# A change to a kernel

A Trainium2 kernel in Tile. Each change is traced through the code before it is run; then its result is given, and at the end why.

## The reference

~~~python
import numpy as np
import jax
import jax.numpy as jnp
def _softmax(x, axis=-1):
    return jax.nn.softmax(x, axis=axis)
def _gelu(x):
    return jax.nn.gelu(x, approximate=True)
def _silu(x):
    return jax.nn.silu(x)
def _sigmoid(x):
    return jax.nn.sigmoid(x)
def _layernorm(x, axis=-1, eps=1e-05):
    m = jnp.mean(x, axis=axis, keepdims=True)
    v = jnp.var(x, axis=axis, keepdims=True)
    return (x - m) / jnp.sqrt(v + eps)
def _scatter_add(tgt, idx, src, axis=0):
    return tgt.at[idx].add(src)
def _segment_sum(src, seg, n):
    return jax.ops.segment_sum(src, seg, n)
kernel_name = 'mk_gnn_ffn_d1_gnn_r8_3a3d5f'
def setup_inputs(seed: int=0):
    np.random.seed(seed)
    _w = jnp.asarray
    def _rec_inputs():
        import jax
        import jax.numpy as jnp
        _gk = jax.random.key(seed)
        x = -0.0003713 + 1 * jax.random.normal(jax.random.fold_in(_gk, 1), (6250, 256), jnp.float32)
        _s = jax.random.randint(jax.random.fold_in(_gk, 2), (50000,), 0, 6250, jnp.int32)
        _d = jax.random.randint(jax.random.fold_in(_gk, 3), (50000,), 0, 6250, jnp.int32)
        _loop = jnp.arange(6250, dtype=jnp.int32)
        src = jnp.concatenate([_s, _d, _loop])
        dst = jnp.concatenate([_d, _s, _loop])
        _o = jnp.argsort(dst, stable=True)
        src = src[_o]
        dst = dst[_o]
        return (x, src, dst)
    x, src, dst = _rec_inputs()
    def _L0_gnn_setup():
        import jax, jax.numpy as jnp
        import numpy as np
        N_NODES = 6250
        N_EDGES = 200000
        IN_FEATS = 256
        N_HIDDEN = 256
        key = jax.random.key(seed)
        k1, k2, k3, k4 = jax.random.split(key, 4)
        features = jax.random.normal(k1, (N_NODES, IN_FEATS), dtype=jnp.float32)
        edge_src = jax.random.randint(k2, (N_EDGES,), 0, N_NODES, dtype=jnp.int32)
        edge_dst = jax.random.randint(k3, (N_EDGES,), 0, N_NODES, dtype=jnp.int32)
        W = jax.random.normal(k4, (IN_FEATS, N_HIDDEN), dtype=jnp.float32) * (1.0 / np.sqrt(IN_FEATS))
        b = jnp.zeros((N_HIDDEN,), dtype=jnp.float32)
        return {'features': features, 'edge_src': edge_src, 'edge_dst': edge_dst, 'W': W, 'b': b}
    _L0_gnn_all = _L0_gnn_setup()
    _L0_gnn_in = {k: v for k, v in _L0_gnn_all.items() if k in ('W', 'b')}
    del _L0_gnn_all
    def _L0_ffn_setup():
        import jax, jax.numpy as jnp
        import numpy as np
        TOP_K = 2
        LN_EPS = 1e-05
        key = jax.random.key(seed)
        ks = jax.random.split(key, 8)
        B, S, D, E, H = (16, 1024, 256, 8, 1024)
        x = jax.random.normal(ks[0], (B, S, D), dtype=jnp.float32)
        Wr = jax.random.normal(ks[1], (D, E), dtype=jnp.float32) * 0.1
        br = jnp.zeros((E,), dtype=jnp.float32)
        ln_g = jnp.ones((E, D), dtype=jnp.float32)
        ln_b = jnp.zeros((E, D), dtype=jnp.float32)
        W1 = jax.random.normal(ks[2], (E, D, H), dtype=jnp.float32) * (1.0 / np.sqrt(D))
        b1 = jnp.zeros((E, H), dtype=jnp.float32)
        W2 = jax.random.normal(ks[3], (E, H, D), dtype=jnp.float32) * (1.0 / np.sqrt(H))
        b2 = jnp.zeros((E, D), dtype=jnp.float32)
        return {'x': x, 'Wr': Wr, 'br': br, 'ln_g': ln_g, 'ln_b': ln_b, 'W1': W1, 'b1': b1, 'W2': W2, 'b2': b2}
    _L0_ffn_all = _L0_ffn_setup()
    _L0_ffn_in = {k: v for k, v in _L0_ffn_all.items() if k in ('Wr', 'br', 'ln_g', 'ln_b', 'W1', 'b1', 'W2', 'b2')}
    del _L0_ffn_all
    return {'x': x, 'src': src, 'dst': dst, 'L0_gnn_W': _L0_gnn_in['W'], 'L0_gnn_b': _L0_gnn_in['b'], 'L0_ffn_Wr': _L0_ffn_in['Wr'], 'L0_ffn_br': _L0_ffn_in['br'], 'L0_ffn_ln_g': _L0_ffn_in['ln_g'], 'L0_ffn_ln_b': _L0_ffn_in['ln_b'], 'L0_ffn_W1': _L0_ffn_in['W1'], 'L0_ffn_b1': _L0_ffn_in['b1'], 'L0_ffn_W2': _L0_ffn_in['W2'], 'L0_ffn_b2': _L0_ffn_in['b2']}
def reference(x, src, dst, L0_gnn_W, L0_gnn_b, L0_ffn_Wr, L0_ffn_br, L0_ffn_ln_g, L0_ffn_ln_b, L0_ffn_W1, L0_ffn_b1, L0_ffn_W2, L0_ffn_b2):
    import jax
    import jax.numpy as jnp
    def _L0_gnn_ref(features, edge_src, edge_dst, W, b):
        import jax, jax.numpy as jnp
        import numpy as np
        N_NODES = 6250
        N_EDGES = 200000
        IN_FEATS = 256
        N_HIDDEN = 256
        ones = jnp.ones(edge_src.shape[0], dtype=features.dtype)
        out_deg = jax.ops.segment_sum(ones, edge_src, num_segments=N_NODES)
        in_deg = jax.ops.segment_sum(ones, edge_dst, num_segments=N_NODES)
        norm_src = jax.lax.rsqrt(jnp.maximum(out_deg, 1.0))
        norm_dst = jax.lax.rsqrt(jnp.maximum(in_deg, 1.0))
        xw = features @ W
        msg = xw[edge_src] * norm_src[edge_src][:, None]
        agg = jax.ops.segment_sum(msg, edge_dst, num_segments=N_NODES)
        h = agg * norm_dst[:, None] + b
        return jax.nn.relu(h)
    def _L0_ffn_ref(x, Wr, br, ln_g, ln_b, W1, b1, W2, b2):
        import jax, jax.numpy as jnp
        import numpy as np
        TOP_K = 2
        LN_EPS = 1e-05
        B, S, D = x.shape
        N = B * S
        xt = x.reshape(N, D)
        logits = xt @ Wr + br
        probs = jax.nn.softmax(logits, axis=-1)
        top_p, top_idx = jax.lax.top_k(probs, TOP_K)
        weights = top_p / top_p.sum(axis=-1, keepdims=True)
        mu = xt.mean(axis=-1, keepdims=True)
        var = ((xt - mu) ** 2).mean(axis=-1, keepdims=True)
        xn = (xt - mu) * jax.lax.rsqrt(var + LN_EPS)
        xe = xn[None, :, :] * ln_g[:, None, :] + ln_b[:, None, :]
        h = jax.nn.gelu(jnp.einsum('end,edh->enh', xe, W1) + b1[:, None, :], approximate=False)
        y = jnp.einsum('enh,ehd->end', h, W2) + b2[:, None, :]
        y_tok = jnp.transpose(y, (1, 0, 2))
        sel = jnp.take_along_axis(y_tok, top_idx[:, :, None], axis=1)
        out = (weights[:, :, None] * sel).sum(axis=1)
        return out.reshape(B, S, D)
    x = x + _L0_gnn_ref(_layernorm(x, axis=-1), src, dst, L0_gnn_W, L0_gnn_b)
    x = x + _L0_ffn_ref(_layernorm(x, axis=-1)[None], L0_ffn_Wr, L0_ffn_br, L0_ffn_ln_g, L0_ffn_ln_b, L0_ffn_W1, L0_ffn_b1, L0_ffn_W2, L0_ffn_b2)[0]
    return x
_drawn_inputs = setup_inputs
def setup_inputs(seed=0):
    import zlib
    import numpy as np
    out = dict(_drawn_inputs(seed))
    spreads = {'L0_gnn_b': (0.0, 0.1),
     'L0_ffn_br': (0.0, 0.1),
     'L0_ffn_ln_g': (1.0, 0.2),
     'L0_ffn_ln_b': (0.0, 0.1),
     'L0_ffn_b1': (0.0, 0.1),
     'L0_ffn_b2': (0.0, 0.1)}
    factors = {}
    for name, (base, spread) in spreads.items():
        noise = np.random.default_rng([zlib.crc32(name.encode()), seed]).standard_normal(out[name].shape)
        drawn = base * np.exp(spread * noise) if base else spread * noise
        out[name] = jnp.asarray(drawn.astype(out[name].dtype))
    for name, factor in factors.items():
        out[name] = (out[name] * factor).astype(out[name].dtype)
    return out
~~~

## The kernel

This version passes the check below. Parts that the changes do not touch are left out, as marked.

~~~python
from contextlib import ExitStack
import concourse.bass as bass
import concourse.tile as tile
from concourse import mybir
from concourse._compat import with_exitstack
from concourse.masks import make_identity
F32 = mybir.dt.float32
BF16 = mybir.dt.bfloat16
I32 = mybir.dt.int32
AF = mybir.ActivationFunctionType
ALU = mybir.AluOpType
AX = mybir.AxisListType
PSUM = bass.MemoryType.PSUM
DRAM = bass.MemoryType.DRAM
P = 128
EPS = 1e-5
@with_exitstack
def gnn_then_moe(
    ctx: ExitStack,
    tc: tile.TileContext,
    x: bass.AP,
    src: bass.AP,
    dst: bass.AP,
    gnn_w: bass.AP,
    gnn_b: bass.AP,
    wr: bass.AP,
    br: bass.AP,
    wcat: bass.AP,
    b2: bass.AP,
    out: bass.AP,
):
    nc = tc.nc
    N, D = x.shape
    NE = src.shape[0]
    E = wr.shape[1]
    KD = D // P
    WROW = wcat.shape[1]
    H = (WROW - 2 * KD) * P // (KD * P + D + 1)
    HC = H // P
    NT = -(-N // P)
    NPAD = NT * P
    LASTROWS = N - (NT - 1) * P
    GT = 7
    NG = NT // GT
    assert NT % GT == 0
# ... lines 46 to 56 stand in the diff
    GC = 32
    TB = 256
    SB = TB // P
    NB = (2 * N + E * (TB - 1)) // TB
    GS = (9, 8, 8, 8, 7, 5, 4)
    assert sum(GS) == NT
    GMAX = max(GS)
    STEPN = BE * N / NE
    STEPN = int(STEPN * 16) / 16
    SLACK = 48.0
    CLOSE = []
    for t in range(NT):
        CLOSE.append(min(NBE - 1, max(0, -int(-((t + 1) * P + SLACK) // STEPN) - 1)))
    CLOSE[NT - 1] = NBE - 1
    for t in range(NT):
        for b in range(CLOSE[t] + 1, NBE):
            assert STEPN * b - SLACK >= (t + 1) * P or t == NT - 1
    SURE = []
    for g in range(len(GS)):
        n = min(N, P * sum(GS[: g + 1]))
        SURE.append(max(0, (2 * n - E * (TB - 1)) // TB))
    SURE[-1] = NB
    STEPS = [k - (SURE[g - 1] if g else 0) for g, k in enumerate(SURE)]
    MMAX = max(STEPS)
    CAPR = -(-N // TB) * TB + TB
    BLANK = E * CAPR
    GONE = BLANK + TB
    NXS = GONE + 2 * P
    XW = D + 4
    OW2 = KD * H
    OB1 = OW2 + HC * D
    OG = OB1 + HC
    OB = OG + KD
    assert WROW == OB + KD
    dram = ctx.enter_context(tc.tile_pool(name="dram", bufs=1, space=DRAM))
    const = ctx.enter_context(tc.tile_pool(name="const", bufs=1))
    route = ctx.enter_context(tc.tile_pool(name="route", bufs=1))
    ytab = dram.tile([NPAD, NPC * D], BF16, name="ytab")
    stray = dram.tile([NPAD + P, D], F32, name="stray")
    xs = dram.tile([NXS, XW], F32, name="xs")
    wr_sb = const.tile([P, KD, E], F32, name="wr_sb")
    gw_sb = const.tile([P, KD, D], F32, name="gw_sb")
    gb_sb = const.tile([P, D], F32, name="gb_sb")
    br_sb = const.tile([P, E], F32, name="br_sb")
    b2_sb = const.tile([E, D], F32, name="b2_sb")
    split = LASTROWS // 32 * 32
    edges = ctx.enter_context(tc.tile_pool(name="edges", bufs=1))
    accpool = ctx.enter_context(tc.tile_pool(name="acc", bufs=1))
    hist_stack = ExitStack()
    hl = hist_stack.enter_context(tc.tile_pool(name="hl", bufs=1, side="right"))
    accT = accpool.tile([P, KD, NPAD], F32, name="accT")
    nd = route.tile([P, NT], F32, name="nd")
    deg_in = route.tile([P, NT], F32, name="deg_in")
    def inv_sqrt(pool, v, n, tag, bias=None):
        sd = pool.tile([P, n], F32, tag=tag + "_sd", name=tag + "_sd")
        if bias is None:
            nc.scalar.activation(sd, v, AF.Sqrt)
        else:
            nc.scalar.activation(sd, v, AF.Sqrt, bias=bias)
        rs = pool.tile([P, n], F32, tag=tag + "_rs", name=tag + "_rs")
        nc.vector.reciprocal(rs, sd)
        return rs
    def stats(pool, mv, v):
        st = pool.tile([P, 6], F32, tag="bnst", name="bnst")
        nc.vector.bn_stats(st, v)
        nc.vector.bn_aggr(mv, st)
# ... lines 123 to 132 stand in the diff
    relT = edges.tile([P, NCOL], BF16, name="relT")
    win_i = edges.tile([1, NBE], I32, name="win_i")
# ... lines 135 to 169 stand in the diff
        for g in range(NG):
            t0, t1 = g * GT, min((g + 1) * GT, NT - 1)
            nc.sync.dma_start(
                xres[:, t0:t1, :],
                x[t0 * P : t1 * P, :].rearrange("(t p) d -> p t d", p=P),
            )
        for r0, r1 in ((0, split), (split, LASTROWS)):
# ... lines 177 to 222 stand in the diff
        order = const.tile([P, E], F32, name="order")
        nc.gpsimd.iota(order, pattern=[[-1, E]], base=E, channel_multiplier=0,
                       allow_small_or_imprecise_dtypes=True)
        first_row = const.tile([P, E], F32, name="first_row")
        nc.gpsimd.iota(first_row, pattern=[[CAPR, E]], base=0, channel_multiplier=0,
                       allow_small_or_imprecise_dtypes=True)
# ... lines 229 to 358 stand in the diff
            name="slp", bufs=1, space=PSUM
        ) as slp:
            before = sl.tile([P, P], F32, name="before")
            nc.gpsimd.memset(before, 1.0)
            nc.gpsimd.affine_select(
                out=before, in_=before, compare_op=ALU.is_gt, fill=0.0, base=0,
                pattern=[[-1, P]], channel_multiplier=1,
            )
            dump = sl.tile([P, 1], F32, name="dump")
            nc.vector.tensor_scalar(dump, pcol, float(NPAD), None, op0=ALU.add)
            flats = stray.rearrange("(p r) c -> p (r c)", p=P)
            width = (NPAD + P) // P * D
            for c0 in range(0, width, 6400):
# ... lines 372 to 389 stand in the diff
                dcol = sl.tile([P, 1], F32, name="dcol")
                nc.vector.tensor_copy(dcol, mine[:, bass.ds(c, 1)])
                raw = sl.tile([P, NPC * D], BF16, name="raw")
                nc.gpsimd.indirect_dma_start(
                    out=raw, out_offset=None, in_=ytab,
                    in_offset=bass.IndirectOffsetOnAxis(ap=scol, axis=0),
                )
                whole = sl.tile([P, D], F32, name="whole")
                nc.vector.tensor_tensor(whole, raw[:, :D], raw[:, D : 2 * D], ALU.add)
                nc.vector.tensor_tensor(whole, whole, raw[:, 2 * D :], ALU.add)
                dT = slp.tile([P, P], F32, name="dT")
                nc.tensor.transpose(dT, dcol.to_broadcast([P, P]), ident)
                same = sl.tile([P, P], F32, name="same")
                nc.vector.scalar_tensor_tensor(
                    same, dT, dcol, ones, op0=ALU.is_equal, op1=ALU.mult
                )
                earlier = sl.tile([P, P], F32, name="earlier")
                dup = sl.tile([P, 1], F32, name="dup")
                nc.vector.scalar_tensor_tensor(
                    earlier, dT, dcol, before, op0=ALU.is_equal, op1=ALU.mult,
                    accum_out=dup,
                )
                first = sl.tile([P, 1], F32, name="first")
                nc.vector.tensor_scalar(first, dup, 0.0, None, op0=ALU.is_equal)
                keep = sl.tile([P, 1], F32, name="keep")
                nc.vector.scalar_tensor_tensor(
                    keep, dcol, 0.0, first, op0=ALU.is_ge, op1=ALU.mult
                )
                to = sl.tile([P, 1], F32, name="to")
                nc.vector.tensor_tensor(to, dcol, dump, ALU.subtract)
                nc.vector.tensor_tensor(to, to, keep, ALU.mult)
                to_i = sl.tile([P, 1], I32, name="to_i")
                nc.vector.tensor_tensor(to_i, to, dump, ALU.add)
                ps = slp.tile([P, D], F32, name="ps")
                nc.tensor.matmul(ps, same, whole, start=True, stop=True)
                sums = sl.tile([P, D], F32, name="sums")
                nc.scalar.copy(sums, ps)
                nc.gpsimd.indirect_dma_start(
                    out=stray,
                    out_offset=bass.IndirectOffsetOnAxis(ap=to_i, axis=0),
                    in_=sums, in_offset=None, compute_op=ALU.add,
                )
            for t in range(NT):
                back = sl.tile([P, D], F32, tag="back", name="back")
                nc.sync.dma_start(back, stray[t * P : (t + 1) * P, :])
                for k in range(KD):
                    ptb = slp.tile([P, P], F32, tag="ptb", name="ptb")
                    nc.tensor.transpose(ptb, back[:, k * P : (k + 1) * P], ident)
                    nc.vector.tensor_copy(accT[:, k, t * P : (t + 1) * P], ptb)
    early_stack.close()
    def ordered(engine, ap, top, before):
        loads, (v,) = nc.values_load_multi_w_load_instructions(
            ap, engines=(engine,), min_val=0, max_val=top,
            skip_runtime_bounds_check_because="made from counts that stay in range",
            bass_reorder=False,
        )
        if before is not None:
            for ins in loads:
                tc.add_manual_dep(
                    ins.ins, before.ins.name,
# ... lines 450 to 455 left out
    msgp = ctx.enter_context(tc.tile_pool(name="msg", bufs=3 * CE))
    selp = ctx.enter_context(tc.tile_pool(name="sel", bufs=3))
    mps = ctx.enter_context(tc.tile_pool(name="mps", bufs=2, space=PSUM))
    s3 = ctx.enter_context(tc.tile_pool(name="s3", bufs=2))
    sa = ctx.enter_context(tc.tile_pool(name="sa", bufs=1, space=PSUM))
    r = ctx.enter_context(tc.tile_pool(name="r", bufs=1))
# ... lines 462 to 469 left out
    def tile_sums(t, i, n, x2, mv1):
        x_t = s3.tile([P, D], F32, tag="x_t", name="x_t")
        if t < NT - 1:
            nc.sync.dma_start(x_t, x[t * P : (t + 1) * P, :])
        else:
            nc.vector.memset(x_t, 0.0)
            for r0, r1 in ((0, split), (split, LASTROWS)):
                nc.sync.dma_start(x_t[r0:r1, :], x[t * P + r0 : t * P + r1, :])
        pw = psum("pa")[:, :D]
        for k in range(KD):
            nc.tensor.matmul(
                pw, accT[:, k, t * P : (t + 1) * P], gw_sb[:, k, :],
                start=(k == 0), stop=(k == KD - 1),
            )
        h = s3.tile([P, D], F32, tag="h", name="h")
        nc.vector.scalar_tensor_tensor(
            h, pw, nd[:, t : t + 1], gb_sb, op0=ALU.mult, op1=ALU.add
# ... lines 487 to 490 left out
        stats(s3, mv1[:, i, :], x2[:, i, :])
    def running(bufs, first, n):
        a, d, i = first, 1, 0
        while d < n:
            b = bufs[i % 2]
# ... lines 496 to 499 left out
    def route_group(g, t0, n, x2, mv1):
        last_group = g == len(GS) - 1
        has_last = t0 + n == NT
        rs1 = inv_sqrt(s3, mv1[:, :n, 1], n, "l1", eps)
        rowt = s3.tile([P, GMAX, XW], F32, tag="rowt", name="rowt")
        mv2 = s3.tile([P, GMAX, 2], F32, tag="mv2", name="mv2")
        logits = r.tile([P, n, E], F32, tag="logits", name="logits")
        for i in range(n):
            nc.vector.tensor_scalar(
                rowt[:, i, :D], x2[:, i, :], mv1[:, i, 0:1], rs1[:, i : i + 1],
                op0=ALU.subtract, op1=ALU.mult,
            )
            stats(s3, mv2[:, i, :], rowt[:, i, :D])
            pt = psum("pb").rearrange("p (k q) -> p k q", q=P)
            for k in range(KD):
                nc.tensor.transpose(pt[:, k, :], rowt[:, i, k * P : (k + 1) * P], ident)
            xtT = s3.tile([P, KD, P], F32, tag="xtT", name="xtT")
# ... lines 517 to 528 left out
        for i in range(n):
            nc.scalar.activation(
                rowt[:, i, :D], rowt[:, i, :D], AF.Identity,
                bias=shift[:, i : i + 1], scale=rs2[:, i : i + 1],
# ... lines 533 to 589 left out
        base = small("base", E)
# ... lines 591 to 639 left out
        if m:
# ... lines 641 to 652 left out
            upto = running([small(f"upto{i}", E) for i in range(2)], ready, E)
# ... lines 654 to 694 left out
            nc.vector.tensor_scalar(
                some, some, -float(P), float(E * P), op0=ALU.mult, op1=ALU.add
            )
            wrow_i = s3.tile([1, MMAX], I32, tag="wrow_i", name="wrow_i")
# ... lines 699 to 702 left out
        nc.vector.tensor_tensor(
            wfull, hot[:, :n, :], rowt[:, :n, D + 1 : D + 2].to_broadcast([P, n, E]), ALU.mult
        )
        nc.vector.tensor_tensor(
            w2nd, hot[:, n:, :], rowt[:, :n, D + 2 : D + 3].to_broadcast([P, n, E]), ALU.mult
        )
        nc.vector.tensor_tensor(wfull, wfull, w2nd, ALU.add)
        for i in range(n):
            t = t0 + i
            pt = psum("pb")[:E, :P]
            nc.tensor.transpose(pt, wfull[:, i, :], ident)
            wT = s3.tile([E, P], F32, tag="wT", name="wT")
            nc.scalar.copy(wT, pt)
            pb = psum("pa")[:, :D]
            nc.tensor.matmul(pb, wT, b2_sb, start=True, stop=True)
            keep = s3.tile([P, D], F32, tag="keep", name="keep")
            nc.vector.tensor_tensor(keep, pb, x2[:, i, :], ALU.add)
            if t < NT - 1:
                parts = ((0, P),)
            else:
                parts = ((0, split), (split, LASTROWS))
            for r0, r1 in parts:
                d = nc.sync.dma_start(out[t * P + r0 : t * P + r1, :], keep[r0:r1, :])
                for o in adds:
                    tc.declare_no_dep(d.ins, o.ins, reason="rows of other tokens")
                bases.append(d)
        return steps
    def expert_step(steps, i):
        m, code, row_i, wrow_i = steps
        w = wgt.tile([P, WROW], F32, tag="w", name="w")
        wv = ordered(
            mybir.EngineType.SP, wrow_i[0:1, i : i + 1], (E - 1) * P, state["w_prev"]
        )
        state["w_prev"] = nc.sync.dma_start(w, wcat[bass.ds(wv, P), :])
        xin = fin.tile([P, SB, XW], F32, tag="xin", name="xin")
        rv = ordered(
            mybir.EngineType.SP, row_i[0:1, i : i + 1], BLANK, state["w_prev"]
# ... lines 740 to 745 left out
        to = fin.tile([P, SB], F32, tag="to", name="to")
        nc.vector.scalar_tensor_tensor(
            to, xin[:, :, D], 0.0, dump_out, op0=ALU.is_equal, op1=ALU.mult
        )
        to_i = fin.tile([P, SB], I32, tag="to_i", name="to_i")
        nc.vector.scalar_tensor_tensor(
            to_i, xin[:, :, D], -1.0, to, op0=ALU.add, op1=ALU.add
        )
        gate = fin.tile([P, SB], F32, tag="gate", name="gate")
        is1 = fin.tile([P, SB], F32, tag="is1", name="is1")
        nc.vector.tensor_tensor(gate, xin[:, :, D + 1], xin[:, :, D + 2], ALU.subtract)
        nc.vector.scalar_tensor_tensor(
            is1, xin[:, :, D + 3], code[:, i : i + 1], gate, op0=ALU.is_equal, op1=ALU.mult
        )
        nc.vector.tensor_tensor(gate, is1, xin[:, :, D + 2], ALU.add)
        pt = ftp.tile([P, KD, TB], F32, tag="ptf", name="ptf")
        for k in range(KD):
            for s in range(SB):
                nc.tensor.transpose(
                    pt[:, k, s * P : (s + 1) * P], xin[:, s, k * P : (k + 1) * P], ident
                )
        xeT = fw.tile([P, KD, TB], F32, tag="xeT", name="xeT")
        for k in range(KD):
            nc.vector.tensor_scalar(
                xeT[:, k, :], pt[:, k, :], w[:, OG + k : OG + k + 1],
                w[:, OB + k : OB + k + 1], op0=ALU.mult, op1=ALU.add,
            )
        hT = fh.tile([P, HC, TB], F32, tag="hT", name="hT")
        for c in range(HC):
# ... lines 775 to 778 left out
            for k in range(KD):
                nc.tensor.matmul(
                    ph[:, c % 2, :], w[:, k * H + c * P : k * H + (c + 1) * P],
                    xeT[:, k, :], start=(k == 0), stop=(k == KD - 1),
                )
            nc.scalar.activation(
                hT[:, c, :], ph[:, c % 2, :], AF.Gelu, bias=w[:, OB1 + c : OB1 + c + 1]
            )
        py = fyp.tile([P, SB, D], F32, tag="py", name="py")
        yo = fin.tile([P, SB, D], F32, tag="yo", name="yo")
        pair = []
        for s in range(SB):
# ... lines 791 to 797 left out
            nc.vector.tensor_scalar(
                yo[:, s, :], py[:, s, :], gate[:, s : s + 1], None, op0=ALU.mult
            )
        for s in range(SB):
            ad = nc.gpsimd.indirect_dma_start(
                out=out, out_offset=bass.IndirectOffsetOnAxis(ap=to_i[:, s : s + 1], axis=0),
                in_=yo[:, s, :], in_offset=None, compute_op=ALU.add,
            )
            for o in pair:
                tc.declare_no_dep(ad.ins, o.ins, reason="a token is once in a block")
            pair.append(ad)
            adds.append(ad)
        yield
    def all_steps(steps):
        m = steps[0]
        runs = [expert_step(steps, i) for i in range(m)]
        next(runs[0])
        for i in range(m):
            if i + 1 < m:
                next(runs[i + 1])
            for _ in runs[i]:
                yield
# ... lines 820 to 825 stand in the diff
    tiles_done = 0
    group, in_group, t_base = 0, 0, 0
    x2 = mv1 = None
    work = None
    HISTB = len(starts) * 2 // 3
    ready_at = []
    for g in range(len(GS)):
        ready_at.append(max(CLOSE[sum(GS[: g + 1]) - 1], HISTB))
    left = 0
    for b in range(NBE):
        msgs = []
        for j in range(CE):
            c = b * CE + j
            msg = msgp.tile([P, NPC * D], BF16, tag="msg", name="msg")
            nc.gpsimd.indirect_dma_start(
                out=msg, out_offset=None, in_=ytab,
                in_offset=bass.IndirectOffsetOnAxis(ap=srcT[:, c : c + 1], axis=0),
            )
            msgs.append(msg)
        oh = selp.tile([P, CE, WIN], BF16, tag="oh", name="oh")
        nc.vector.tensor_tensor(
            oh, iota_w,
            relT[:, b * CE : (b + 1) * CE, None].to_broadcast([P, CE, WIN]),
            ALU.is_equal,
        )
        pm = mps.tile([P, KD, WIN], F32, tag="pm", name="pm")
        for k in range(KD):
            for j in range(CE):
                for q in range(NPC):
                    nc.tensor.matmul(
                        pm[:, k, :], msgs[j][:, q * D + k * P : q * D + (k + 1) * P],
                        oh[:, j, :], start=(j == 0 and q == 0),
                        stop=(j == CE - 1 and q == NPC - 1),
                    )
        w = ordered(mybir.EngineType.DVE, win_i[0:1, b : b + 1], NPAD - WIN, added)
        added = nc.vector.tensor_tensor(
            accT[:, :, bass.ds(w, WIN)], accT[:, :, bass.ds(w, WIN)], pm, ALU.add
        )
        if done < len(starts):
            upto = min(len(starts), (b + 1) * len(starts) // HISTB)
            for c0 in starts[done:upto]:
                count(cnt_pool, hist_d, "dst", c0)
            done = upto
            if done == len(starts):
                nc.vector.tensor_scalar(deg_in, hist_d, 1.0, None, op0=ALU.max)
                nc.scalar.activation(deg_in, deg_in, AF.Sqrt)
                nc.vector.reciprocal(nd, deg_in)
                hist_stack.close()
                wgt = ffn_stack.enter_context(tc.tile_pool(name="wgt", bufs=2))
                fin = ffn_stack.enter_context(tc.tile_pool(name="fin", bufs=2))
                fw = ffn_stack.enter_context(tc.tile_pool(name="fw", bufs=2))
                fh = ffn_stack.enter_context(tc.tile_pool(name="fh", bufs=1))
                ftp = ffn_stack.enter_context(tc.tile_pool(name="ftp", bufs=1, space=PSUM))
                fhp = ffn_stack.enter_context(tc.tile_pool(name="fhp", bufs=2, space=PSUM))
                fyp = ffn_stack.enter_context(tc.tile_pool(name="fyp", bufs=1, space=PSUM))
        if work is not None:
            blocks = max(1, ready_at[group] - b)
            for _ in range(-(-left // blocks)):
# ... lines 884 to 886 left out
        if done == len(starts):
            while tiles_done < NT and CLOSE[tiles_done] <= b:
# ... lines 889 to 895 left out
                if in_group == GS[group]:
                    if work is not None:
                        for _ in work:
# ... lines 899 to 907 left out
    assert tiles_done == NT
    if work is not None:
        for _ in work:
            pass
    ffn_stack.close()
# ... lines 913 to 915 left out
def kernel(**inputs):
# ... lines 917 to 921 left out
    E, D, H = w1.shape
# ... lines 923 to 932 left out
    feeds = {
        "x": inp["x"],
        "src": inp["src"],
        "dst": inp["dst"],
        "gnn_w": inp["L0_gnn_W"],
        "gnn_b": inp["L0_gnn_b"],
        "wr": inp["L0_ffn_Wr"],
        "br": inp["L0_ffn_br"],
        "wcat": wcat,
        "b2": inp["L0_ffn_b2"],
# ... lines 943 to 957 left out
~~~

## The check

Each version is built for the chip and then run in the instruction-level simulator with its race detector on. The run must end, and the outputs must be finite and agree with the reference within bounds. A version can fail by a data race, a semaphore race, a deadlock, NaN or inf, wrong values, a read of memory that it has not written, or a refusal by the build. The simulator fills memory that was never written with NaN and refuses most reads of bytes that still belong to an earlier tile. Tile gives a tile its slot at its first write; tiles of one tag take their slots in the order in which the code first writes them, while other ready work may be reordered; a deadlock over slots is found when the kernel is built.

## Change 1, to the kernel above

~~~diff
--- before.py
+++ after.py
@@ -46,11 +46,12 @@
     FULL = NE // P
     REST = NE - FULL * P
     NCH = FULL + (1 if REST else 0)
-    CE = 6
+    CE = 7
     BE = CE * P
     NBE = -(-NE // BE)
     LASTE = NE - (NBE - 1) * BE
     NCOL = NBE * CE
+    assert NBE <= P
     WIN = 64
     NPC = 3
     NOWHERE = -1000000
@@ -123,10 +124,10 @@
     early_stack = ExitStack()
     early = early_stack.enter_context(tc.tile_pool(name="early", bufs=1))
     xres = early.tile([P, NT, D], F32, name="xres")
-    NR = (P, NBE - P)
-    dst_f = [early.tile([n, BE], F32, name=f"dst_f{h}") for h, n in enumerate(NR)]
-    bad = [early.tile([n, BE], F32, name=f"bad{h}") for h, n in enumerate(NR)]
+    dst_f = early.tile([NBE, BE], F32, name="dst_f")
+    inside = early.tile([NBE, BE], F32, name="inside")
     flag_i = early.tile([1, 1], I32, name="flag_i")
+    flat = {n: hl.tile([P, NCH], I32, name=f"{n}_flat") for n in ("src", "dst")}
     lo = {n: hl.tile([P, NCH], BF16, name=f"{n}_lo") for n in ("src", "dst")}
     hi = {n: hl.tile([P, NCH], BF16, name=f"{n}_hi") for n in ("src", "dst")}
     srcT = edges.tile([P, NCOL], I32, name="srcT")
@@ -135,35 +136,67 @@
     iota_lo = hl.tile([P, P, GC], BF16, name="iota_lo")
     iota_hi = hl.tile([P, NT, GC], BF16, name="iota_hi")
     iota_w = edges.tile([P, CE, WIN], BF16, name="iota_w")
-    scale = early.tile([P, NT], F32, name="scale")
-    mv = early.tile([P, NT, 2], F32, name="mv")
-    with tc.tile_pool(name="rows", bufs=1) as rows, tc.tile_pool(
+    accf = accT.rearrange("p k n -> p (k n)")
+    def digits(pool, name, pin):
+        for op, by, to in (
+            (ALU.bitwise_and, P - 1, lo), (ALU.logical_shift_right, 7, hi)
+        ):
+            part = pool.tile([P, NCH], I32, tag="part", name="part")
+            ins = nc.vector.tensor_scalar(part, flat[name], by, None, op0=op)
+            if pin:
+                tc.keep_in_program_order(ins)
+            nc.vector.tensor_copy(to[name], part)
+    def count(pool, hist, name, c0):
+        n = min(GC, NCH - c0)
+        oh_hi = pool.tile([P, NT, GC], BF16, tag="oh_hi", name="oh_hi")
+        nc.vector.tensor_tensor(
+            oh_hi[:, :, :n], iota_hi[:, :, :n],
+            hi[name][:, None, c0 : c0 + n].to_broadcast([P, NT, n]), ALU.is_equal,
+        )
+        oh_lo = pool.tile([P, P, GC], BF16, tag="oh_lo", name="oh_lo")
+        nc.vector.tensor_tensor(
+            oh_lo[:, :, :n], iota_lo[:, :, :n],
+            lo[name][:, None, c0 : c0 + n].to_broadcast([P, P, n]), ALU.is_equal,
+        )
+        for c in range(n):
+            nc.tensor.matmul(
+                hist, oh_lo[:, :, c], oh_hi[:, :, c],
+                start=(c0 + c == 0), stop=(c0 + c == NCH - 1),
+            )
+    starts = list(range(0, NCH, GC))
+    with tc.manual_schedule(
+        engines={mybir.EngineType.DVE, mybir.EngineType.Activation}
+    ), tc.tile_pool(
+        name="rows", bufs=1
+    ) as rows, tc.tile_pool(
         name="rowsp", bufs=2, space=PSUM
-    ) as rowsp:
-        flat = {}
-        rows_i = {}
-        for name, v, pad in (("src", src, 0), ("dst", dst, NOWHERE)):
-            f = rows.tile([P, NCH], I32, name=f"{name}_flat")
-            nc.vector.memset(f[:, FULL:NCH], NPAD - 1)
-            b = rows.tile([NR[1], BE], I32, name=f"{name}_b")
-            nc.vector.memset(b, pad)
-            a = rows.tile([P, BE], I32, name=f"{name}_a")
-            flat[name] = f
-            rows_i[name] = (a, b)
-        for name, v in (("src", src), ("dst", dst)):
-            f, (a, b) = flat[name], rows_i[name]
+    ) as rowsp, tc.tile_pool(
+        name="s1h", bufs=1, space=PSUM
+    ) as s1h:
+        s1_stack = ExitStack()
+        s1o = s1_stack.enter_context(tc.tile_pool(name="s1o", bufs=2, side="right"))
+        in_rows = {n: rows.tile([NBE, BE], I32, name=f"{n}_rows") for n in ("src", "dst")}
+        zeros = const.tile([P, SB * XW], F32, name="zeros")
+        nc.vector.memset(flat["src"][:, FULL:NCH], NPAD - 1)
+        low = NBE // 32 * 32
+        nc.vector.memset(in_rows["src"][low:, :], 0)
+        nc.vector.memset(in_rows["dst"][low:, :], NOWHERE)
+        nc.vector.memset(zeros, 0.0)
+        def load_flat(name, v):
+            f = flat[name]
             nc.sync.dma_start(f[:, :FULL], v[: FULL * P].rearrange("(p c) -> p c", p=P))
             if REST:
                 nc.sync.dma_start(
                     f[:REST, FULL:NCH], v[FULL * P :].rearrange("(p c) -> p c", c=1)
                 )
-            nc.scalar.dma_start(a, v[: P * BE].rearrange("(p c) -> p c", p=P))
+        load_flat("src", src)
+        for name, v in (("src", src), ("dst", dst)):
             nc.scalar.dma_start(
-                b[: NR[1] - 1, :],
-                v[P * BE : (NBE - 1) * BE].rearrange("(p c) -> p c", c=BE),
+                in_rows[name][: NBE - 1, :],
+                v[: (NBE - 1) * BE].rearrange("(p c) -> p c", c=BE),
             )
             nc.scalar.dma_start(
-                b[NR[1] - 1 : NR[1], :LASTE],
+                in_rows[name][NBE - 1 : NBE, :LASTE],
                 v[(NBE - 1) * BE :].rearrange("(p c) -> p c", p=1),
             )
         nc.vector.memset(xres[:, NT - 1, :], 0.0)
@@ -177,46 +210,37 @@
             nc.sync.dma_start(
                 xres[r0:r1, NT - 1, :], x[(NT - 1) * P + r0 : (NT - 1) * P + r1, :]
             )
-        nc.scalar.dma_start(gw_sb, gnn_w.rearrange("(k p) d -> p k d", p=P))
-        nc.scalar.dma_start(wr_sb, wr.rearrange("(k p) e -> p k e", p=P))
-        nc.scalar.dma_start(b2_sb, b2)
-        nc.scalar.dma_start(
+        nc.vector.memset(flat["dst"][:, FULL:NCH], NPAD - 1)
+        load_flat("dst", dst)
+        nc.sync.dma_start(gw_sb, gnn_w.rearrange("(k p) d -> p k d", p=P))
+        nc.sync.dma_start(wr_sb, wr.rearrange("(k p) e -> p k e", p=P))
+        nc.sync.dma_start(b2_sb, b2)
+        nc.sync.dma_start(
             gb_sb, bass.AP(tensor=gnn_b.tensor, offset=gnn_b.offset, ap=[[0, P], [1, D]])
         )
-        nc.scalar.dma_start(
+        nc.sync.dma_start(
             br_sb, bass.AP(tensor=br.tensor, offset=br.offset, ap=[[0, P], [1, E]])
         )
-        ident = const.tile([P, P], F32, name="ident")
-        make_identity(nc, ident)
         nc.gpsimd.iota(iota_hi, pattern=[[1, NT], [0, GC]], base=0, channel_multiplier=0,
                        allow_small_or_imprecise_dtypes=True)
         nc.gpsimd.iota(iota_lo, pattern=[[1, P], [0, GC]], base=0, channel_multiplier=0,
                        allow_small_or_imprecise_dtypes=True)
-        nc.gpsimd.memset(accT, 0.0)
+        pcol = const.tile([P, 1], F32, name="pcol")
+        nc.gpsimd.iota(pcol, pattern=[[0, 1]], base=0, channel_multiplier=1,
+                       allow_small_or_imprecise_dtypes=True)
+        ident = const.tile([P, P], F32, name="ident")
+        make_identity(nc, ident)
+        s_f = rows.tile([NBE, BE], F32, name="s_f")
+        nc.gpsimd.tensor_copy(s_f, in_rows["src"])
+        nc.gpsimd.tensor_copy(dst_f, in_rows["dst"])
         nc.gpsimd.iota(iota_w, pattern=[[0, CE], [1, WIN]], base=0, channel_multiplier=0,
                        allow_small_or_imprecise_dtypes=True)
-        ones = const.tile([P, P], F32, name="ones")
-        nc.vector.memset(ones, 1.0)
         after = const.tile([P, P], F32, name="after")
         nc.gpsimd.memset(after, 1.0)
         nc.gpsimd.affine_select(
             out=after, in_=after, compare_op=ALU.is_gt, fill=0.0, base=0,
             pattern=[[1, P]], channel_multiplier=-1,
         )
-        pcol = const.tile([P, 1], F32, name="pcol")
-        nc.gpsimd.iota(pcol, pattern=[[0, 1]], base=0, channel_multiplier=1,
-                       allow_small_or_imprecise_dtypes=True)
-        eps = const.tile([P, 1], F32, name="eps")
-        nc.vector.memset(eps, EPS)
-        dump_xs = const.tile([P, 2], F32, name="dump_xs")
-        dump_out = const.tile([P, 2], F32, name="dump_out")
-        for s in range(2):
-            nc.vector.tensor_scalar(
-                dump_xs[:, s : s + 1], pcol, float(GONE + s * P), None, op0=ALU.add
-            )
-            nc.vector.tensor_scalar(
-                dump_out[:, s : s + 1], pcol, float(N + 1 + s * P), None, op0=ALU.add
-            )
         tok1 = const.tile([P, NT], F32, name="tok1")
         nc.gpsimd.iota(tok1, pattern=[[P, NT]], base=1, channel_multiplier=1,
                        allow_small_or_imprecise_dtypes=True)
@@ -229,130 +253,149 @@
         step_no = const.tile([P, MMAX], F32, name="step_no")
         nc.gpsimd.iota(step_no, pattern=[[1, MMAX]], base=0, channel_multiplier=0,
                        allow_small_or_imprecise_dtypes=True)
-        zeros = const.tile([P, SB * XW], F32, name="zeros")
-        nc.vector.memset(zeros, 0.0)
-        valid = const.tile([P, 1], F32, name="valid")
-        nc.vector.tensor_scalar(valid, pcol, float(LASTROWS), None, op0=ALU.is_lt)
-        accf = accT.rearrange("p k n -> p (k n)")
+        HEAD = 3072
+        for c0 in range(0, HEAD, 1024):
+            nc.vector.memset(accf[:, c0 : c0 + 1024], 0.0)
+        for c0 in range(HEAD, KD * NPAD, 2048):
+            n = min(2048, KD * NPAD - c0)
+            nc.scalar.copy(accf[:, c0 : c0 + n], zeros[:, 0:1].to_broadcast([P, n]))
+        ones = const.tile([P, P], F32, name="ones")
+        nc.vector.memset(ones, 1.0)
+        eps = const.tile([P, 1], F32, name="eps")
+        nc.vector.memset(eps, EPS)
+        digits(rows, "src", False)
         nc.sync.dma_start(
             xs[BLANK : BLANK + TB, :].rearrange("(p s) d -> p (s d)", p=P), zeros
         )
-        for name in ("src", "dst"):
-            part_i = rows.tile([P, NCH], I32, tag="part_i", name="part_i")
-            nc.vector.tensor_scalar(part_i, flat[name], P - 1, None, op0=ALU.bitwise_and)
-            nc.vector.tensor_copy(lo[name], part_i)
-            part_j = rows.tile([P, NCH], I32, tag="part_i", name="part_j")
-            nc.vector.tensor_scalar(
-                part_j, flat[name], 7, None, op0=ALU.logical_shift_right
-            )
-            nc.vector.tensor_copy(hi[name], part_j)
-        strays = rows.tile([P, 2, 2], F32, name="strays")
-        nc.vector.memset(strays, 0.0)
-        wrow = rowsp.tile([1, 2, P], F32, tag="wrow", name="wrow")
-        for h in range(2):
-            n = NR[h]
-            s_f = rows.tile([n, BE], F32, tag="s_f", name="s_f")
-            nc.gpsimd.tensor_copy(s_f, rows_i["src"][h])
-            nc.gpsimd.tensor_copy(dst_f[h], rows_i["dst"][h])
-            w_f = rows.tile([n, 1], F32, tag="w_f", name="w_f")
-            nc.vector.tensor_scalar(
-                w_f, dst_f[h][:, 0:1], float(NPAD - WIN), None, op0=ALU.min
-            )
-            rel = rows.tile([n, BE], F32, tag="rel", name="rel")
-            nc.vector.tensor_scalar(rel, dst_f[h], w_f, None, op0=ALU.subtract)
-            early_b = rows.tile([n, 1], F32, tag="early_b", name="early_b")
-            nc.vector.tensor_scalar(
-                early_b, pcol[:n], STEPN, STEPN * h * P - SLACK, op0=ALU.mult, op1=ALU.add
-            )
-            real = rows.tile([n, BE], F32, tag="real", name="real")
-            nc.vector.tensor_scalar(
-                real, dst_f[h], early_b, -100000.0, op0=ALU.is_lt, op1=ALU.mult
-            )
-            nc.vector.tensor_tensor(rel, rel, real, ALU.add)
-            nc.vector.tensor_scalar(real, dst_f[h], 0.0, None, op0=ALU.is_ge)
-            nc.vector.scalar_tensor_tensor(
-                bad[h], rel, 0.0, real, op0=ALU.is_lt, op1=ALU.mult,
-                accum_out=strays[:n, h, 0:1],
-            )
-            nc.vector.scalar_tensor_tensor(
-                real, rel, float(WIN), real, op0=ALU.is_ge, op1=ALU.mult,
-                accum_out=strays[:n, h, 1:2],
-            )
-            nc.vector.tensor_tensor(bad[h], bad[h], real, ALU.add)
-            nc.tensor.transpose(wrow[:, h, :n], w_f, ident[:n, :n])
-            nc.vector.tensor_copy(win_i[:, h * P : h * P + n], wrow[:, h, :n])
-            b0 = h * P
-            for v, vT in ((s_f, srcT), (rel, relT)):
-                vT3 = vT.rearrange("p (b j) -> p j b", j=CE)
-                for j0 in range(0, CE, 3):
-                    pt = rowsp.tile([P, 3, P], F32, tag="ptE", name="ptE")
-                    for j in range(j0, j0 + 3):
-                        nc.tensor.transpose(
-                            pt[:, j - j0, :n], v[:, j * P : (j + 1) * P], ident[:n, :n]
+        sums = rows.tile([P, NT], F32, name="sums")
+        mean_n = rows.tile([P, NT], F32, name="mean_n")
+        sqs = rows.tile([P, NT], F32, name="sqs")
+        shift0 = rows.tile([P, NT], F32, name="shift0")
+        junk = rows.tile([P, D], F32, name="junk")
+        hist = s1h.tile([P, NT], F32, name="hist")
+        chunks = iter(starts)
+        def counts(n):
+            for _, c0 in zip(range(n), chunks):
+                count(s1o, hist, "src", c0)
+        counts(2)
+        for t in range(NT):
+            nc.scalar.activation(junk, xres[:, t, :], AF.Identity,
+                                 accum_out=sums[:, t : t + 1])
+        counts(9)
+        nc.vector.tensor_scalar(mean_n, sums, -1.0 / D, None, op0=ALU.mult)
+        for t in range(NT):
+            nc.scalar.activation(junk, xres[:, t, :], AF.Square, bias=mean_n[:, t : t + 1],
+                                 accum_out=sqs[:, t : t + 1])
+        nc.scalar.activation(sqs, sqs, AF.Sqrt, bias=eps, scale=1.0 / D)
+        srcP = srcT.rearrange("p (b j) -> p j b", j=CE)
+        relP = relT.rearrange("p (b j) -> p j b", j=CE)
+        def turn(v, to):
+            for j0 in range(0, CE, 4):
+                m = min(4, CE - j0)
+                pt = rowsp.tile([P, 4, P], F32, tag="ptE", name="ptE")
+                for j in range(j0, j0 + m):
+                    nc.tensor.transpose(
+                        pt[:, j - j0, :NBE], v[:, j * P : (j + 1) * P], ident[:NBE, :NBE]
+                    )
+                nc.scalar.copy(to[:, j0 : j0 + m, :], pt[:, :m, :NBE])
+        turn(s_f, srcP)
+        w_f = rows.tile([NBE, 1], F32, name="w_f")
+        nc.vector.tensor_scalar(
+            w_f, dst_f[:, 0:1], float(NPAD - WIN), None, op0=ALU.min
+        )
+        late = rows.tile([NBE, 1], F32, name="late")
+        nc.vector.tensor_scalar(
+            late, pcol[:NBE], STEPN, -SLACK, op0=ALU.mult, op1=ALU.add
+        )
+        rel = rows.tile([NBE, BE], F32, name="rel")
+        nc.vector.tensor_scalar(
+            rel, dst_f, late, -100000.0, op0=ALU.is_lt, op1=ALU.mult
+        )
+        nc.vector.scalar_tensor_tensor(
+            rel, rel, w_f, dst_f, op0=ALU.subtract, op1=ALU.add
+        )
+        turn(rel, relP)
+        counts(9)
+        rs0 = rows.tile([P, NT], F32, name="rs0")
+        nc.vector.reciprocal(rs0, sqs)
+        nc.vector.tensor_tensor(shift0, mean_n, rs0, ALU.mult)
+        for t in range(NT):
+            nc.scalar.activation(xres[:, t, :], xres[:, t, :], AF.Identity,
+                                 bias=shift0[:, t : t + 1], scale=rs0[:, t : t + 1])
+        counts(len(starts))
+        deg = rows.tile([P, NT], F32, name="deg")
+        nc.vector.tensor_scalar(deg, hist, 1.0, None, op0=ALU.max)
+        nsd = rows.tile([P, NT], F32, name="nsd")
+        nc.scalar.activation(nsd, deg, AF.Sqrt)
+        wrow = rowsp.tile([1, P], F32, tag="wrow", name="wrow")
+        nc.tensor.transpose(wrow[:, :NBE], w_f, ident[:NBE, :NBE])
+        nc.vector.tensor_copy(win_i, wrow[:, :NBE])
+        ns = rows.tile([P, NT], F32, name="ns")
+        nc.vector.reciprocal(ns, nsd)
+        within = rows.tile([NBE, 1], F32, name="within")
+        dump_xs = const.tile([P, 2], F32, name="dump_xs")
+        dump_out = const.tile([P, 2], F32, name="dump_out")
+        valid = const.tile([P, 1], F32, name="valid")
+        flag_f = rows.tile([1, 1], F32, name="flag_f")
+        total = rowsp.tile([P, 1], F32, tag="total", name="total")
+        def the_rest(g):
+            if g == 0:
+                nc.vector.tensor_scalar(
+                    inside, rel, 0.0, float(WIN - 1), op0=ALU.max, op1=ALU.min
+                )
+            elif g == 1:
+                nc.vector.scalar_tensor_tensor(
+                    inside, inside, 0.0, rel, op0=ALU.add, op1=ALU.is_equal,
+                    accum_out=within,
+                )
+                nc.tensor.matmul(total, ones[:NBE, :], within, start=True, stop=True)
+            elif g == 3:
+                nc.vector.tensor_scalar(
+                    flag_f, total[0:1, :], -1.0, float(NE), op0=ALU.mult, op1=ALU.add
+                )
+                nc.vector.tensor_copy(flag_i, flag_f)
+            elif g == 2:
+                for s in range(2):
+                    nc.vector.tensor_scalar(
+                        dump_xs[:, s : s + 1], pcol, float(GONE + s * P), None, op0=ALU.add
+                    )
+                    nc.vector.tensor_scalar(
+                        dump_out[:, s : s + 1], pcol, float(N + 1 + s * P), None, op0=ALU.add
+                    )
+                nc.vector.tensor_scalar(valid, pcol, float(LASTROWS), None, op0=ALU.is_lt)
+        s1_stack.close()
+        with tc.tile_pool(name="s1y", bufs=2, side="right") as s1y:
+            ys_, ybs = {}, {}
+            for g in range(NG + 1):
+                if g < NG:
+                    y = ys_[g] = s1y.tile([P, GT, D], F32, tag="y", name="y")
+                    yb = ybs[g] = s1y.tile([P, GT, NPC * D], BF16, tag="yb", name="yb")
+                    for i in range(GT):
+                        t = g * GT + i
+                        nc.scalar.activation(yb[:, i, :D], xres[:, t, :], AF.Copy,
+                                             scale=ns[:, t : t + 1])
+                    for i in range(GT):
+                        t = g * GT + i
+                        nc.vector.scalar_tensor_tensor(
+                            y[:, i, :], xres[:, t, :], ns[:, t : t + 1], yb[:, i, :D],
+                            op0=ALU.mult, op1=ALU.subtract,
                         )
-                    nc.vector.tensor_copy(
-                        vT3[:, j0 : j0 + 3, b0 : b0 + n], pt[:, :, :n]
+                    if g % 2 == 0:
+                        nc.scalar.copy(yb[:, :, D : 2 * D], y)
+                    else:
+                        nc.vector.tensor_copy(yb[:, :, D : 2 * D], y)
+                    the_rest(g)
+                if g:
+                    y, yb = ys_[g - 1], ybs[g - 1]
+                    nc.vector.tensor_tensor(
+                        yb[:, :, 2 * D :], y, yb[:, :, D : 2 * D], ALU.subtract
                     )
-        total = rowsp.tile([P, 4], F32, tag="total", name="total")
-        nc.tensor.matmul(
-            total, ones, strays.rearrange("p a b -> p (a b)"), start=True, stop=True
-        )
-        flag_f = rows.tile([P, 1], F32, name="flag_f")
-        nc.vector.tensor_reduce(flag_f, total, AX.X, ALU.add)
-        nc.vector.tensor_copy(flag_i, flag_f[0:1, :])
-    def count(pool, hist, name, c0):
-        n = min(GC, NCH - c0)
-        oh_lo = pool.tile([P, P, GC], BF16, tag="oh_lo", name="oh_lo")
-        nc.vector.tensor_tensor(
-            oh_lo[:, :, :n], iota_lo[:, :, :n],
-            lo[name][:, None, c0 : c0 + n].to_broadcast([P, P, n]), ALU.is_equal,
-        )
-        oh_hi = pool.tile([P, NT, GC], BF16, tag="oh_hi", name="oh_hi")
-        nc.vector.tensor_tensor(
-            oh_hi[:, :, :n], iota_hi[:, :, :n],
-            hi[name][:, None, c0 : c0 + n].to_broadcast([P, NT, n]), ALU.is_equal,
-        )
-        for c in range(n):
-            nc.tensor.matmul(
-                hist, oh_lo[:, :, c], oh_hi[:, :, c],
-                start=(c0 + c == 0), stop=(c0 + c == NCH - 1),
-            )
-    starts = list(range(0, NCH, GC))
-    with tc.tile_pool(name="s1o", bufs=2) as s1o, tc.tile_pool(
-        name="s1h", bufs=1, space=PSUM
-    ) as s1h:
-        hist = s1h.tile([P, NT], F32, name="hist")
-        done = 0
-        for g in range(NG):
-            upto = (g + 1) * len(starts) // NG
-            for c0 in starts[done:upto]:
-                count(s1o, hist, "src", c0)
-            done = upto
-            for t in range(g * GT, (g + 1) * GT):
-                stats(s1o, mv[:, t, :], xres[:, t, :])
-        rs0 = inv_sqrt(s1o, mv[:, :, 1], NT, "ln", eps)
-        deg = s1o.tile([P, NT], F32, tag="deg", name="deg")
-        nc.vector.tensor_scalar(deg, hist, 1.0, None, op0=ALU.max)
-        ns = inv_sqrt(s1o, deg, NT, "ns")
-        nc.vector.tensor_tensor(scale, rs0, ns, ALU.mult)
-    with tc.tile_pool(name="s1y", bufs=2) as s1y:
-        for g in range(NG):
-            y = s1y.tile([P, GT, D], F32, tag="y", name="y")
-            yb = s1y.tile([P, GT, NPC * D], BF16, tag="yb", name="yb")
-            for i in range(GT):
-                t = g * GT + i
-                nc.vector.tensor_scalar(
-                    y[:, i, :], xres[:, t, :], mv[:, t, 0:1], scale[:, t : t + 1],
-                    op0=ALU.subtract, op1=ALU.mult,
-                )
-            nc.scalar.copy(yb[:, :, :D], y)
-            nc.vector.tensor_tensor(y, y, yb[:, :, :D], ALU.subtract)
-            nc.scalar.copy(yb[:, :, D : 2 * D], y)
-            nc.vector.tensor_tensor(yb[:, :, 2 * D :], y, yb[:, :, D : 2 * D], ALU.subtract)
-            nc.sync.dma_start(
-                ytab[g * GT * P : (g + 1) * GT * P, :].rearrange("(t p) d -> p t d", p=P),
-                yb,
-            )
+                    nc.sync.dma_start(
+                        ytab[(g - 1) * GT * P : g * GT * P, :].rearrange(
+                            "(t p) d -> p t d", p=P
+                        ),
+                        yb,
+                    )
     n_stray = nc.values_load(flag_i[0:1, 0:1], min_val=0, max_val=NCOL * P)
     with tc.If(n_stray > 0):
         with tc.tile_pool(name="sl", bufs=1) as sl, tc.tile_pool(
@@ -372,18 +415,21 @@
                 nc.sync.dma_start(flats[:, c0 : c0 + 6400], accf[:, :6400])
             mine = sl.tile([P, NCOL], F32, name="mine")
             m3 = mine.rearrange("p (b j) -> p b j", j=CE)
-            for h in range(2):
-                n = NR[h]
-                nc.vector.scalar_tensor_tensor(
-                    dst_f[h], dst_f[h], 1.0, bad[h], op0=ALU.add, op1=ALU.mult
-                )
-                nc.vector.tensor_scalar(dst_f[h], dst_f[h], -1.0, None, op0=ALU.add)
-                for j in range(CE):
-                    ptm = slp.tile([P, P], F32, tag="ptm", name="ptm")
-                    nc.tensor.transpose(
-                        ptm[:, :n], dst_f[h][:, j * P : (j + 1) * P], ident[:n, :n]
-                    )
-                    nc.vector.tensor_copy(m3[:, h * P : h * P + n, j], ptm[:, :n])
+            nc.vector.tensor_scalar(
+                inside, inside, -1.0, 1.0, op0=ALU.mult, op1=ALU.add
+            )
+            nc.vector.scalar_tensor_tensor(
+                dst_f, dst_f, 1.0, inside, op0=ALU.add, op1=ALU.mult
+            )
+            nc.vector.tensor_scalar(
+                dst_f, dst_f, -1.0, -1.0, op0=ALU.add, op1=ALU.max
+            )
+            for j in range(CE):
+                ptm = slp.tile([P, P], F32, tag="ptm", name="ptm")
+                nc.tensor.transpose(
+                    ptm[:, :NBE], dst_f[:, j * P : (j + 1) * P], ident[:NBE, :NBE]
+                )
+                nc.vector.tensor_copy(m3[:, :, j], ptm[:, :NBE])
             with tc.For_i(0, NCOL, 1) as c:
                 scol = sl.tile([P, 1], I32, name="scol")
                 nc.vector.tensor_copy(scol, srcT[:, bass.ds(c, 1)])
@@ -820,6 +866,7 @@
     cnt_pool = hist_stack.enter_context(tc.tile_pool(name="cnt", bufs=2, side="right"))
     dhp = hist_stack.enter_context(tc.tile_pool(name="dh", bufs=1, space=PSUM))
     hist_d = dhp.tile([P, NT], F32, name="hist_d")
+    digits(cnt_pool, "dst", True)
     ffn_stack = ExitStack()
     added = None
     done = 0
~~~

### Trace

1. The hunks in order.
- H1: `CE` goes 6 to 7. `BE`=896, `NBE`=ceil(106250/896)=119, `LASTE`=106250-118*896=522, `NCOL`=833. `FULL`=830, `REST`=10, `NCH`=831.
- H2: `dst_f` and `inside` become single [119,896] tiles; `flat` moves to pool `hl`.
- H3: `scale` and `mv` go; `digits` and `count` are defined early; a `manual_schedule` block covers DVE and ACT; pools `s1h` (PSUM) and `s1o` open inside; `in_rows`, memsets from `low`, new loads.
- H4: `flat["dst"]` load; constant loads move to SP; GpSimd instructions are reordered; `s_f`, `dst_f` copies.
- H5: `accT` is zeroed by DVE and ACT; layernorm runs on ACT with `accum_out`; `turn`; new `rel`; `the_rest`; three-piece bf16 split; PSUM tags `ptE`, `wrow`, `total`, `hist`.
- H6: the stray branch uses `inside`.
- H7: `digits(cnt_pool, "dst", True)`.

2. Are the edge rows fully written? `low` = 119//32*32 = 96. The memsets cover partitions 96..118, starting on a quadrant boundary. The first DMA writes rows 0..117 (118*896=105728 edges), the second writes row 118, columns 0..521. Columns 522..895 of row 118 keep the pad, 0 for src and `NOWHERE` for dst. No byte is unwritten, and Tile orders memset before DMA on the overlap. The 118-partition DMA uses k=2 engines by the Trainium skill, "DMA: Bandwidth & Descriptors": 59 descriptors of 3584 B each, far under the 65,535 limit. `flat` column 830 is memset to 6271, then 10 rows are loaded; node 6271 is padding.

3. Is `accT` zeroed everywhere? `KD*NPAD` = 12544. DVE covers 0..3071. ACT starts at 3072, 5120, 7168, 9216, 11264, the last with n=1280, ending at 12544. The source `zeros[:, 0:1]` is written by `nc.vector.memset(zeros, 0.0)` earlier. The stray branch's copy from `accf[:, :6400]` still reads zeros.

4. Source histogram. `starts` has 26 entries (0..800), the last with n=31. In `zip(range(n), chunks)` the range is drawn first, so no chunk is lost at the end of a call. The calls take 2, 9, 9, then the remaining 6. `start` is set at c0+c=0, `stop` at 830. `hist` is its own PSUM tile in `s1h`, so the `turn` transposes in between land in other banks and leave its written-bits alone. `digits(rows, "src", False)` writes `lo["src"]` and `hi["src"]` before `counts(2)`. Tag `part` has one slot: and, copy, shift, copy, each released by the copy that follows.

5. PSUM total. `ptE` [P,4,128] fp32 is 2 KiB, one bank, times 2; `wrow` 2; `total` 2; `hist` 1. That is 7 of 8 banks, all closed before `slp` opens.

6. Layernorm values. `mean_n` = -mean; `sqs` = sum (x-mean)^2; `Sqrt` with `scale=1.0 / D`, `bias=eps` gives the deviation; `shift0` = -mean*rs0; `xres` becomes x*rs0+shift0. `tile_sums` reloads x from DRAM, so the in-place write is harmless. Padded rows give sqrt(1e-5), finite. Does the accumulator start fresh on each activation? The Trainium skill, "ScalarE activation tables: per-element evaluation and per-set limits", says only that results are added into the engine's accumulator; the reset is not stated, and `stats` used another route. This stays a small open risk.

7. The split. Piece 1 = bf16(x*ns); `y` = x*ns - piece 1; piece 2 = bf16(y); piece 3 = y - piece 2, written one trip later. The sum restores the value. Slots with `bufs=2`: g=0 takes slot 0, g=1 slot 1 and then finishes group 0 (subtract, DMA). g=2's ACT write to `yb` waits on group 0's DMA, which waits on a DVE subtract written in trip 1, ahead of anything in trip 2. g=7 only finishes group 6, rows 5376..6271. No wait points forward in program order.

8. Fixed order on DVE and ACT: can a cycle form through PE slots? `turn(s_f)` uses two `ptE` tiles (m=4, then 3), each freed by its ACT copy. `turn(rel)` needs `rel` from DVE, written after counts 0..10, whose `oh` slots are freed by matmuls that need no ACT. ACT's copies of `rel` precede the normalising activations, which need `rs0` after counts 11..19; those matmuls depend on DVE alone. Every dependence goes to an earlier line, and program order itself is a valid schedule. The semantics of `manual_schedule` are not printed.

9. `rel` and the flag. `rel` = (-100000 if dst<late) - `w_f` + dst, the same as before. `late` = STEPN*p - 48 with STEPN=int(52.706*16)/16=52.6875. A block spans about 52.7 nodes against `WIN`=64. Pads give about -1.1e6. `inside` = clamp(rel,0,63), then equality with `rel`, so real in-window edges are 1 and pads 0. `total` contracts 119 partitions of `within`; `flag_f` = 106250 - total, the stray count, exact in fp32. The order is g=0, 1, 2, 3, so `total` is written before it is read. `relT` is written by an ACT copy from PSUM to a bf16 SBUF tile with step 7, which is legal; values 0..63 are exact, and 64 or more cannot round below 64.

10. Stray branch. `inside` becomes 1-inside. A stray gives (dst+1)-1=dst; an in-window edge gives -1; a pad gives max(-1000000,-1)=-1. `keep` drops -1. `m3[:, :, j]` is [P,119], matching `ptm[:, :NBE]`.

11. SBUF in the first phase, per partition. `const` about 7000 B; `accT` 50176; `edges` 3332+1666+896+476=6370; `hl` 6648 (`flat`) + 6648 + 8192 + 3136 = 24624; `early` 50176+7168=57344; `rows` 7168+3584+3584+3324+1024 and about 2000 small = 20700; `s1o` 2*11328=22656. The sum is about 189 KB. `s1y` needs 2*(7168+10752)=35840 after `s1o` closes: about 202 KB against about 212,800 B. `route`'s later tiles are in lines left out; the margin is about 10 KB.

12. SBUF in the main phase. `msg` grows from 18 to 21 slots of 1536 B (+4608); `sel` grows by 384, `iota_w` by 128; `edges` otherwise barely moves. During the histogram, `hl` carries 6648 more and `cnt` 6648 more for `part`, but the expert pools (`wgt` about 33 KB, `fh` 8 KB) are not yet open. The later total cannot be formed from the printed lines.

13. Moved names. `lo["dst"]`, `hi["dst"]` are written by H7 before the first dst count, from `flat["dst"]`, alive in `hl`. `dump_xs`, `dump_out`, `valid` are written at g=2, before routing. `win_i` [1,119] is fully written. `pcol`, `ident`, `eps`, `ones` precede their readers. The removed blocks held no explicit waits. `CLOSE` for t=47 is min(118, ceil(6192/52.6875)-1=117); for b=118, 52.6875*118-48=6169 is at least 6144, so the assert holds.

14. No printed line yields a fault. Open risks are SBUF room, pool closing order, and builder checks on the new calls. The riskiest new access is the delayed read of `ys_[g - 1]` under two slots, closed by the subtract and DMA standing in trip g, before trip g+1 allocates. The forecast is a pass.

Verdict before the run: it passes the check (chance of passing: 66 in 100).

### Result

The version passed the check. It also gave the right result on a Trainium2 chip.

## Why change 1 passed

A near version gave wrong values:

~~~text
output 0 (6250, 256): relative error 3.694e-02 (under 2e-2 is asked for); farthest at (2051, 109): -0.4319725036621094 for 1.5555025339126587
~~~

From that version to this one:

~~~diff
--- before.py
+++ after.py
@@ -276,5 +276,5 @@
         chunks = iter(starts)
         def counts(n):
-            for c0, _ in zip(chunks, range(n)):
+            for _, c0 in zip(range(n), chunks):
                 count(s1o, hist, "src", c0)
         counts(2)
~~~

The source-degree histogram is now fed in four calls, `counts(2)`, `counts(9)`, `counts(9)`, `counts(len(starts))`, from one shared iterator `chunks = iter(starts)` of 26 entries. The deciding rule comes from the code: `zip` draws its arguments left to right and stops at the first empty one. In `zip(range(n), chunks)` the range is drawn first, so nothing extra is drawn from `chunks`. The calls take 2, 9, 9 and 6 chunks, and all 831 columns reach `hist`.

The near version has `zip(chunks, range(n))`. It draws one more chunk before it finds the range empty, and discards it. The first three calls lose `c0` = 64, 384 and 704: 96 columns, 12288 of 106250 edges. The `start` matmul (column 0) and the `stop` matmul (column 830) survive, and `max` with 1.0 keeps `deg` positive, so nothing is unwritten or NaN. `deg` is too small for many nodes, `ns` too large, and those `ytab` rows are overscaled. That fits the message: finite values, relative error 3.694e-02 against 2e-2. The large miss at (2051, 109) is likely a changed expert choice downstream; the message does not name it.

The kernel before the change needed no such care: it sliced `starts[done:upto]`.

The trace in hindsight. Step 4 decided it: "the range is drawn first, so no chunk is lost", with the split 2, 9, 9, 6. Step 14 ranked `ys_[g - 1]` riskiest instead.

Step 11 is false in "`const` about 7000 B": the printed tiles sum to 8096 B before `step_no` and padding, so the step's total with `s1y` rises from 202054 B to 203150 B, which leaves about 9,700 B of about 212,800 B, and its "about 10 KB" margin still roughly holds. It still fits.

Step 8 rested on the unprinted semantics of `manual_schedule`; steps 11 and 12 on left-out tiles; step 6 left the accumulator reset open. The result settles the `accum_out` sums, SBUF room, pool closing order and builder checks. It does not show whether the `n_stray > 0` branch of step 10 was taken.

To carry over. When a change splits one accumulation loop into several calls that share an iterator, list by hand which items each call takes and confirm that together they cover every item; in `zip`, the bounded range must stand before the shared iterator.
